# A change to a kernel

A Trainium2 kernel in raw Bass. Each change is traced through the code before it is run; then its result is given, and at the end why.

## The inputs

The reference program's inputs, by name, type and shape:

~~~text
x: float32 [8, 256, 256]
condB_tauraws: float32 [8]
cond_256: float32 [8, 64]
condB_bn2: float32 [8]
cond_1024: float32 [8, 256]
itok_B_0_2: int32 [8]
itok_B_0_6: int32 [8]
itok_B_0_63: int32 [8]
L0_cond_tau_ctx: float32 []
L0_cond_Wg: float32 [256, 512]
L0_cond_bg: float32 [256]
L0_cond_Wn1: float32 [64, 256]
L0_cond_bn1: float32 [64]
L0_cond_Wsoma: float32 [256, 256]
L0_cond_bsoma: float32 [256]
L0_cond_Wtemp: float32 [256, 256]
L0_cond_btemp: float32 [256]
L0_cond_Wout: float32 [256, 256]
L0_cond_gamma: float32 [256]
L0_cond_beta: float32 [256]
L0_attn_in_proj_w: float32 [256, 1056]
L0_attn_conv_k: float32 [4, 1, 1056]
L0_attn_conv_b: float32 [1056]
L0_attn_theta: float32 [1, 1, 32, 16, 1]
L0_attn_decay_slopes: float32 [28]
L0_attn_anchor_slopes: float32 [4]
L0_attn_score_scale: float32 [32]
L0_attn_deriv_logits: float32 [3]
L0_attn_W_re: float32 [16, 16]
L0_attn_W_im: float32 [16, 16]
L0_attn_norm_scale: float32 [32]
L0_attn_out_proj_w: float32 [512, 256]
L0_cond2_W1: float32 [256, 64]
L0_cond2_b1: float32 [64]
L0_cond2_v: float32 [64]
L0_ffn_gate_w: float32 [256, 8]
L0_ffn_ew1: float32 [8, 256, 512]
L0_ffn_ew2: float32 [8, 256, 512]
L0_ffn_ew3: float32 [8, 512, 256]
L0_ffn_sw1: float32 [256, 512]
L0_ffn_sw2: float32 [256, 512]
L0_ffn_sw3: float32 [512, 256]
L1_cond_down_w: float32 [8, 256, 128]
L1_cond_down_b: float32 [8, 128]
L1_cond_up_w: float32 [8, 128, 256]
L1_cond_up_b: float32 [8, 256]
L1_cond_ln_g: float32 [8, 256]
L1_cond_ln_b: float32 [8, 256]
L1_attn_wq: float32 [256, 256]
L1_attn_wk: float32 [256, 256]
L1_attn_wv: float32 [256, 256]
L1_attn_wo: float32 [256, 256]
L1_attn_gq: float32 [256]
L1_attn_gk: float32 [256]
L1_attn_gv: float32 [256]
L1_attn_go: float32 [256]
L1_cond2_W: float32 [64, 256, 256]
L1_cond2_b: float32 [64, 256]
L1_ffn_weight: float32 [256, 256]
L1_ffn_bias: float32 [256]
~~~

## The kernel

This version passes the check below. Parts that the changes do not touch are left out, as marked.

~~~python
from contextlib import ExitStack
import concourse.bass as bass
import numpy as np
from concourse import mybir
F32 = mybir.dt.float32
BF16 = mybir.dt.bfloat16
F16 = mybir.dt.float16
I32 = mybir.dt.int32
ACT = mybir.ActivationFunctionType
ALU = mybir.AluOpType
AX = mybir.AxisListType
P = 128
# ... lines 13 to 20 left out
HEADS_B, HD_B = 32, 16
INNER = HEADS_B * HD_B
IC = INNER // P
C_IN = 2 * INNER + HEADS_B
TAPS = 4
NE, FF = 8, 512
EXPERTS = NE + 1
FC = FF // P
BLOCKS = TILES * NS
SLOTS = 2 * BLOCKS + NE
SLOT_PAIRS = SLOTS // 2
NH, HD = 16, 16
MAGIC = 12582912.0
TWO_PI = 6.283185307179586
TWO_PI_HI = 6.28125
TWO_PI_LO = TWO_PI - TWO_PI_HI
PI_SAFE = 3.1415925
NEG = -1e30
VEC_COLS = [("tau", 1 + ND), ("deriv", 3), ("bg", DC), ("btemp", DC), ("bsoma", DC), ("gamma", DC), ("beta", DC),
            ("bn1", 1), ("bn2", 1), ("blend", DC * ND), ("conv_k", TAPS * 9), ("conv_b", 9), ("theta", IC),
            ("slope", 1), ("score_scale", 1), ("norm_re", 1), ("norm_im", 1), ("b1", 1), ("fbias", DC),
            ("eps5", 1), ("eps6", 1), ("half_pi", 1), ("zero", 1)]
VEC = {}
_at = 0
for _name, _n in VEC_COLS:
    VEC[_name] = (_at, _n)
    _at += _n
NVEC = _at
WEIGHTS = {
    "w_g": (P, (2 * DC, D)), "w_n1": (P, (DC, HID)), "w_n2": (HID, (ND,)), "w_soma": (P, (DC, D)),
    "w_temp": (P, (DC, D)), "w_out": (P, (DC, D)), "w_in": (P, (DC, C_IN)), "w_re": (P, (P,)), "w_im": (P, (P,)),
    "w_proj": (P, (IC, D)), "w_1": (P, (DC, HID)), "v_col": (HID, (1,)), "w_route": (P, (DC, NE)),
}
CONSTS = {
    "ident": (P, (P,)), "ones": (P, (1,)), "head_sum": (P, (IC, HEADS_B)),
    "pool_count": (P, (3, 2)), "dist": (HEADS_B, (S,)), "head_sel": (HEADS_B, (IC, P)),
    "causal": (P, (P,)), "expert_no": (P, (NS, NE)),
}
EARLY = ["ident", "ones", "w_n1", "w_soma", "w_g", "w_n2", "dist", "w_temp", "w_out"]
MID = ["w_in", "head_sel", "head_sum", "w_re", "w_im", "w_proj", "w_1", "v_col", "pool_count", "w_route",
       "expert_no"]
N_EARLY, N_MID = len(EARLY) + 1, len(MID) + 1
DVE_MAXIMA, DVE_SLOPES, DVE_SUMS = 4, 23, 44
ORDER_STEPS = 24
CHAIN = {"dve_1": 334, "act_1": 64, "dve_3": 212, "act_3": 98}
PAIRS = TILES // 2
class Signal:
    def __init__(self, sem, per_tile, before):
        self.sem, self.per_tile, self.before, self.given = sem, per_tile, before, 0
    def at(self, t, k, u=None):
        if u is None:
            return t * self.per_tile + (self.before + k)
        return t * (2 * self.per_tile) + (self.before + 2 * (k - 1) + u + 1)
def adaln_attention_ffn(nc, dram, out):
    with ExitStack() as ctx:
        def sb(name, shape, dt=F32):
            return ctx.enter_context(nc.sbuf_tensor(name, shape, dt))
        signals = []
        def signal(name, per_tile=1, before=0):
            signals.append((name, Signal(ctx.enter_context(nc.semaphore(name)), per_tile, before)))
            return signals[-1][1]
        def further(last, n, per_tile):
            signals.append((signals[0][0], Signal(last.sem, per_tile, last.before + n * last.per_tile)))
            return signals[-1][1]
        w = {n: sb(n, [p, *shape]) for n, (p, shape) in (WEIGHTS | CONSTS).items()}
        vecs = sb("vecs", [P, NVEC])
        def col(name, k=0, p=P):
            at = VEC[name][0] + k
            return vecs[0:p, at:at + 1]
        expert_w = sb("expert_w", [P, EXPERTS, 2 * DC * FF + FC * D])
        def up_weight(which, c, m):
            at = (which * DC + c) * FF + m * P
            return expert_w[:, 0, at:at + P]
        def down_weight(m, c):
            at = 2 * DC * FF + m * D + c * P
            return expert_w[:, 0, at:at + P]
        def routed_weight(e, at, n):
            return expert_w[:, bass.ds(e, 1), at:at + n].rearrange("p e n -> p (e n)")
        ids_row = sb("ids_row", [1, 2 * B], I32)
        kind_ids = sb("kind_ids", [P, B], I32)
        decay = sb("decay", [P, 1 + ND])
        blend = sb("blend", [P, DC, ND])
        deriv = sb("deriv_w", [P, 4])
        half_b = sb("half_b", [P, 2 * DC + 1])
        theta_turns = sb("theta_turns", [P, IC])
# ... lines 106 to 127 left out
        class Stream:
            def __init__(self, u, arena):
# ... lines 130 to 147 left out
                self.conv = [unit(2), unit(3)]
                self.p_t, self.inv_den = unit(4, 1, HEADS_B), unit(5, 1, HEADS_B)
                self.phi, self.turns, self.angle, self.sin_t, self.cos_t, self.mean_re, self.mean_im = \
                    (unit(6 + k) for k in range(7))
                self.gtanh, self.gate_s, self.yg = unit(13), unit(14), chunks(15, 4)
# ... lines 153 to 187 left out
            def bank(self, k, n=1, p=P):
                b = self.bank0 + k
                return psum[0:p, b, :] if n == 1 else psum[0:p, b:b + n, :]
# ... lines 191 to 197 left out
        streams = [Stream(0, arena_a), Stream(1, arena_b)]
# ... lines 199 to 233 left out
        dve_chain_1 = signal("dve_chain_1", CHAIN["dve_1"])
        act_chain_1 = signal("act_chain_1", CHAIN["act_1"])
        ctx_ready = signal("ctx_ready")
        pe_soma = signal("pe_soma")
        h1_ready = signal("h1_ready")
        soma_ready = signal("soma_ready")
        pe_gate = signal("pe_gate")
        gate_tanh = signal("gate_tanh")
        pe_mod = signal("pe_mod")
        mod_tanh = signal("mod_tanh")
        mod_ready = signal("mod_ready")
        pe_mod_rows = signal("pe_mod_rows", ND)
        trace_ready = signal("trace_ready", ND)
        pe_trace_used = signal("pe_trace_used", ND)
        temporal_ready = signal("temporal_ready")
        pe_temp = signal("pe_temp")
        temp_tanh = signal("temp_tanh")
        mixed_ready = signal("mixed_ready")
        pe_cond = signal("pe_cond")
        cond_stats = signal("cond_stats")
        cond_std = signal("cond_std")
        cond_norm = signal("cond_norm")
        pe_cond_t = signal("pe_cond_t")
        cond_ready = signal("cond_ready")
        pe_s = signal("pe_s")
        s_copied = signal("s_copied")
        s_clipped = signal("s_clipped")
        p_exp = signal("p_exp")
        p_ready = signal("p_ready")
        pe_val = signal("pe_val", IC)
        val_copied = signal("val_copied", IC)
        pe_zg = signal("pe_zg", IC)
        zg_copied = signal("zg_copied", IC)
        pe_p_rows = signal("pe_p_rows", IC)
        val_ready = signal("val_ready", IC)
        gconv_ready = signal("gconv_ready", IC)
        phi_ready = signal("phi_ready", IC)
# ... lines 271 to 276 stand in the diff
        pe_sq = signal("pe_sq", IC)
        pe_y = signal("pe_y", IC)
        yg_ready = signal("yg_ready", IC)
        rms_sqrt = signal("rms_sqrt")
        rms_ready = signal("rms_ready")
        pe_rms_rows = signal("pe_rms_rows")
        ynorm_ready = signal("ynorm_ready")
        pe_proj = signal("pe_proj")
        x1_ready = signal("x1_ready")
        pe_x1_rows = signal("pe_x1_rows")
        pe_score_hid = signal("pe_score_hid")
        x1_rows_ready = signal("x1_rows_ready")
        score_hid = signal("score_hid")
        pe_score = signal("pe_score")
        score_max = signal("score_max")
        pool_exp = signal("pool_exp")
        pool_p = signal("pool_p")
        pe_pool_t = signal("pe_pool_t")
        pool_t = signal("pool_t")
        pe_pool = signal("pe_pool")
        pool_ready = signal("pool_ready")
        pe_pool_rows = signal("pe_pool_rows")
        pool_rows_ready = signal("pool_rows_ready")
        pe_route = signal("pe_route")
        top_ready = signal("top_ready")
        route_exp = signal("route_exp")
        picks_ready = signal("picks_ready", 1, before=2)
        x1_stored = [signal(f"x1_stored_{u}", 48, before=16) for u in (0, 1)]
        order_in = signal("order_in", 0)
        sort_dve = signal("sort_dve", 0)
        sort_pe = signal("sort_pe", 0)
        ffn_in = [further(x_in[u], PAIRS, 32) for u in (0, 1)]
        rows_got = [signal(f"rows_got_{u}", 16) for u in (0, 1)]
        x2_stored = [further(x1_stored[u], PAIRS, 16) for u in (0, 1)]
        scattered = [signal(f"scattered_{u}", 2 * NS * 16) for u in (0, 1)]
# ... lines 312 to 339 left out
        dve_chain_3 = further(dve_chain_1, PAIRS, CHAIN["dve_3"])
        act_chain_3 = further(act_chain_1, PAIRS, CHAIN["act_3"])
# ... lines 342 to 516 left out
        def _(act):
# ... lines 518 to 532 left out
            def step(t, ins, sig=None):
                sig = sig or chain
                sig.given += 1
                ins.then_inc(sig.sem, 1)
                act.wait_ge(sig.sem, t * period(sig) + (sig.before + sig.given))
            def condition(t):
                for u, s in enumerate(streams):
                    act.wait_ge(pe_soma.sem, pe_soma.at(t, 1, u))
                    step(t, a(s.h1, s.bank(0, p=HID), ACT.Gelu, bias=col("bn1", 0, HID)), h1_ready)
                    step(t, a(s.soma[:, 0, :], s.bank(1), ACT.Gelu, bias=col("bsoma", 0)))
                    step(t, a(s.soma[:, 1, :], s.bank(2), ACT.Gelu, bias=col("bsoma", 1)), soma_ready)
                for u, s in enumerate(streams):
                    act.wait_ge(pe_gate.sem, pe_gate.at(t, 1, u))
                    step(t, a(s.gate_t[:, 0, :], s.bank(3), ACT.Tanh, bias=half_b[:, 0:1], scale=0.5))
                    step(t, a(s.gate_t[:, 1, :], s.bank(0), ACT.Tanh, bias=half_b[:, 1:2], scale=0.5), gate_tanh)
                for u, s in enumerate(streams):
                    act.wait_ge(pe_mod.sem, pe_mod.at(t, 1, u))
                    step(t, a(s.mod, s.bank(1, p=ND), ACT.Tanh, bias=half_b[0:ND, 4:5], scale=0.5), mod_tanh)
                for u, s in enumerate(streams):
                    act.wait_ge(pe_trace_used.sem, pe_trace_used.at(t, ND, u))
                    step(t, a(s.temporal[:, :, :], s.bank(0, 2), ACT.Copy), temporal_ready)
                for u, s in enumerate(streams):
                    act.wait_ge(pe_temp.sem, pe_temp.at(t, 1, u))
                    step(t, a(s.gate_t[:, 0, :], s.bank(2), ACT.Tanh, bias=half_b[:, 2:3], scale=0.5))
                    step(t, a(s.gate_t[:, 1, :], s.bank(3), ACT.Tanh, bias=half_b[:, 3:4], scale=0.5), temp_tanh)
                for u, s in enumerate(streams):
                    act.wait_ge(cond_stats.sem, cond_stats.at(t, 1, u))
                    step(t, a(s.sm(0, NS), s.stat_var, ACT.Sqrt, bias=col("eps5"), scale=0.25), cond_std)
                for u, s in enumerate(streams):
                    act.wait_ge(pe_cond_t.sem, pe_cond_t.at(t, 1, u))
                    step(t, a(s.cond[:, 0, :], s.bank(2), ACT.Identity, bias=col("beta", 0), scale=col("gamma", 0)))
                    step(t, a(s.cond[:, 1, :], s.bank(3), ACT.Identity, bias=col("beta", 1), scale=col("gamma", 1)),
                         cond_ready)
            def z_out(t, s, bank, which, chunk, copied, p=P):
                step(t, a(s.conv[which][0:p, :], s.bank(bank, p=p), ACT.Identity,
                          bias=col("conv_b", chunk, p), scale=col("conv_k", TAPS * chunk + TAPS - 1, p)))
                step(t, a(s.zpad[0:p, which, :, TAPS - 1:], s.bank(bank, p=p).rearrange("p (b n) -> p b n", b=BT),
                          ACT.Copy), copied)
            def scan_attention(t):
                for u, s in enumerate(streams):
                    act.wait_ge(pe_s.sem, pe_s.at(t, 1, u))
                    z_out(t, s, 2, 0, 8, s_copied, HEADS_B)
# ... lines 575 to 602 stand in the diff
                        step(t, a(s.cos_t, s.mean_re, ACT.Square), sq_ready)
                for u, s in enumerate(streams):
                    act.wait_ge(pe_sq.sem, pe_sq.at(t, IC, u))
                    step(t, a(s.rms_b, s.bank(3, p=HEADS_B), ACT.Sqrt, bias=col("eps5", 0, HEADS_B)), rms_sqrt)
            def pool_prompt(t):
                for u, s in enumerate(streams):
                    act.wait_ge(pe_x1_rows.sem, pe_x1_rows.at(t, 1, u))
                    step(t, a(s.x1_rows, s.token_banks(2), ACT.Copy), x1_rows_ready)
                    act.wait_ge(pe_score_hid.sem, pe_score_hid.at(t, 1, u))
                    step(t, a(s.score_h, s.bank(0, p=HID), ACT.Tanh, bias=col("b1", 0, HID)), score_hid)
                for u, s in enumerate(streams):
                    act.wait_ge(score_max.sem, score_max.at(t, 1, u))
                    for g in range(4):
                        step(t, a(s.pool_w[:, g, :], s.masked[:, g, :], ACT.Exp, bias=s.sm(8 + g, 1),
                                  accum_out=s.sm(12 + g, 1)), pool_exp if g == 3 else None)
                for u, s in enumerate(streams):
                    act.wait_ge(pe_pool_t.sem, pe_pool_t.at(t, 1, u))
                    step(t, a(s.pool_wt, s.bank(2, 2), ACT.Copy), pool_t)
                for u, s in enumerate(streams):
                    act.wait_ge(pe_pool.sem, pe_pool.at(t, 1, u))
                    step(t, a(s.pooled, s.bank(0, 2), ACT.Copy), pool_ready)
                for u, s in enumerate(streams):
                    act.wait_ge(pe_pool_rows.sem, pe_pool_rows.at(t, 1, u))
                    step(t, a(s.pooled_rows, s.token_banks(2), ACT.Copy), pool_rows_ready)
                for u, s in enumerate(streams):
                    act.wait_ge(top_ready.sem, top_ready.at(t, 1, u))
                    step(t, a(s.sm(160, NS), s.sm(160, NS), ACT.Exp), route_exp)
            def shared_expert(t):
                for n in range(2 * FC):
                    act.wait_ge(pe_up.sem, pe_up.at(t, n + 1))
                    step(t, a(act_h[n % 2], psum[:, 3 + n % 2, :], ACT.Tanh, scale=0.5), h_tanh)
            def slot_tanh_of(i, k):
                q = k % 2
                act.wait_ge(pe_slot_h.sem, pe_slot_h.at(i, k + 1))
# ... lines 637 to 720 left out
        def _(dve):
# ... lines 722 to 741 left out
            setup(v.tensor_scalar(theta_turns[:, :], vecs[:, at:at + IC], 1.0 / TWO_PI, None, ALU.mult))
# ... lines 743 to 768 left out
            setup(v.tensor_scalar(w["w_re"][:, :], w["w_re"][:, :], col("norm_re"), 0.5, ALU.mult, ALU.mult))
            setup(v.tensor_scalar(w["w_im"][:, :], w["w_im"][:, :], col("norm_im"), 0.5, ALU.mult, ALU.mult))
# ... lines 771 to 807 left out
            def step(t, ins, sig=None, wait=True):
                sig = sig or chain
                sig.given += 1
                ins.then_inc(sig.sem, 1)
                at = (sig.sem, t * period(sig) + (sig.before + sig.given))
                if wait:
                    dve.wait_ge(*at)
                return at
            def averages(t, dst, src, decay_col, last):
                for c in range(DC):
                    for b in range(BT):
                        tokens = slice(b * S, (b + 1) * S)
                        end = (c, b) == (DC - 1, BT - 1)
                        step(t, v.tensor_tensor_scan(dst[:, c, tokens], decay_col.broadcast_to([P, S]), src[:, c, tokens],
                                                     0.0, ALU.mult, ALU.add), last if end else None, wait=end)
            def row_stats(t, s, rows, last):
                for k in range(NS):
                    step(t, v.bn_stats(s.sm(32 + 6 * k, 6), rows[:, k, :]), wait=k == NS - 1)
                step(t, v.memset(s.sm(620, 1), 0.0), wait=False)
                for k in range(NS):
                    end = k == NS - 1
                    step(t, v.bn_aggr(s.sm(24 + 2 * k, 2), s.sm(32 + 6 * k, 6)), last if end else None, wait=end)
            def condition(t):
# ... lines 831 to 833 left out
                for u, s in enumerate(streams):
                    dve.wait_ge(gate_tanh.sem, gate_tanh.at(t, 1, u))
                    step(t, v.scalar_tensor_tensor(s.gated, s.gate_t, 1.0, s.x, ALU.add, ALU.mult), wait=False)
# ... lines 837 to 839 left out
                for d in range(ND):
                    for u, s in enumerate(streams):
                        dve.wait_ge(pe_mod_rows.sem, pe_mod_rows.at(t, d + 1, u))
                        for c in range(DC):
                            step(t, v.scalar_tensor_tensor(s.scaled[d % 2][:, c, :], s.gated[:, c, :], blend[:, c, d:d + 1],
                                                           s.bank(2 + d % 2), ALU.mult, ALU.mult), wait=c == DC - 1)
# ... lines 846 to 854 left out
                for u, s in enumerate(streams):
# ... lines 856 to 858 left out
                    for k in range(NS):
                        end = k == NS - 1
                        step(t, v.tensor_scalar(s.cond_rows[:, k, :], s.token_banks(0)[:, k, :], s.stat[:, k, 0:1],
                                                s.sm(4 + k, 1), ALU.subtract, ALU.mult), cond_norm if end else None, wait=end)
            def tap(t, s, which, chunk, p, j, last):
                acc = s.conv[which][0:p, :].rearrange("p (b n) -> p b n", b=BT)
                return step(t, v.scalar_tensor_tensor(acc, s.zpad[0:p, which, :, j:j + S],
                                                      col("conv_k", TAPS * chunk + j, p), acc, ALU.mult, ALU.add),
                            last if j == TAPS - 2 else None, wait=False)
            def scan_attention(t):
                one = w["ones"][:, 0:1]
                done = [None, None]
                for j in range(TAPS - 1):
                    for u, s in enumerate(streams):
                        if j:
                            dve.wait_ge(*done[u])
                        else:
                            dve.wait_ge(s_copied.sem, s_copied.at(t, 1, u))
                        done[u] = tap(t, s, 0, 8, HEADS_B, j, None)
                for u, s in enumerate(streams):
                    raw = s.conv[0][0:HEADS_B, :]
                    dve.wait_ge(*done[u])
                    done[u] = step(t, v.tensor_scalar(raw, raw, col("score_scale", 0, HEADS_B), 20.0, ALU.mult, ALU.min),
                                   wait=False)
                for u, s in enumerate(streams):
                    raw = s.conv[0][0:HEADS_B, :]
                    dve.wait_ge(*done[u])
                    step(t, v.tensor_scalar(raw, raw, -20.0, None, ALU.max), s_clipped, wait=False)
                for u, s in enumerate(streams):
                    dve.wait_ge(p_exp.sem, p_exp.at(t, 1, u))
                    by_batch = s.p_t.rearrange("p (b n) -> p b n", b=BT)
                    step(t, v.tensor_tensor(by_batch, by_batch, time_w[:, None, :].broadcast_to([HEADS_B, BT, S]), ALU.mult))
                    for b in range(BT):
                        tokens = slice(b * S, (b + 1) * S)
                        step(t, v.tensor_tensor_scan(s.inv_den[:, tokens], one[0:HEADS_B, :].broadcast_to([HEADS_B, S]),
# ... lines 894 to 900 stand in the diff
                        for j in range(TAPS - 1):
                            for which, chunk, last in ((0, c, val_ready), (1, IC + c, gconv_ready)):
                                if j:
                                    dve.wait_ge(*done[which])
# ... lines 905 to 910 stand in the diff
                        done[u] = step(t, round_to_even(s.turns, s.turns), wait=False)
                    for part in (TWO_PI_HI, TWO_PI_LO):
                        for u, s in enumerate(streams):
                            dve.wait_ge(*done[u])
                            done[u] = step(t, v.scalar_tensor_tensor(s.phi, s.turns, -part, s.phi, ALU.mult, ALU.add),
                                           wait=False)
                    for u, s in enumerate(streams):
                        dve.wait_ge(*done[u])
                        step(t, v.tensor_scalar(s.angle, s.phi, PI_SAFE, -PI_SAFE, ALU.min, ALU.max), angle_ready, wait=False)
                    for u, s in enumerate(streams):
                        dve.wait_ge(linear_ready.sem, linear_ready.at(t, c + 1, u))
                        done[u] = step(t, v.tensor_tensor(s.turns, s.turns, s.conv[0], ALU.mult), wait=False)
                    for u, s in enumerate(streams):
                        dve.wait_ge(pe_p_rows.sem, pe_p_rows.at(t, c + 1, u))
                        dve.wait_ge(*done[u])
# ... lines 926 to 932 stand in the diff
                        weighed = [step(t, v.tensor_tensor(part, s.phi, part, ALU.mult), wait=False)
                                   for part in (s.cos_t, s.sin_t)]
                        summed = []
                        for mean, part, at in ((s.mean_re, s.cos_t, weighed[0]), (s.mean_im, s.sin_t, weighed[1])):
                            dve.wait_ge(*at)
                            for b in range(BT):
                                tokens = slice(b * S, (b + 1) * S)
                                at = step(t, v.tensor_tensor_scan(mean[:, tokens], one.broadcast_to([P, S]), part[:, tokens],
                                                                  0.0, ALU.mult, ALU.add), wait=False)
                            summed.append(at)
                        for mean, at in zip((s.mean_re, s.mean_im), summed):
# ... lines 944 to 952 stand in the diff
                for u, s in enumerate(streams):
                    dve.wait_ge(pe_rms_rows.sem, pe_rms_rows.at(t, 1, u))
                    step(t, v.tensor_tensor(s.yg, s.yg, s.bank(0, 4), ALU.mult), ynorm_ready)
                for u, s in enumerate(streams):
                    dve.wait_ge(pe_proj.sem, pe_proj.at(t, 1, u))
                    step(t, v.tensor_tensor(s.x, s.x, s.bank(0, 2), ALU.add), x1_ready)
            def pool_prompt(t):
                for u, s in enumerate(streams):
                    now = s.sm(600, 3 * BT)
                    step(t, v.tensor_copy(now.rearrange("p (b k) -> p b k", b=BT), kind[:, bass.ds((t * 2 + u) * BT, BT), :]))
                for u, s in enumerate(streams):
                    for b in range(BT):
                        cnt = s.sm(56 + 2 * b, 2)
                        step(t, v.tensor_scalar(cnt, w["pool_count"][:, 0, :], s.sm(600 + 3 * b, 1), None, ALU.mult))
                        for k in (1, 2):
                            step(t, v.scalar_tensor_tensor(cnt, w["pool_count"][:, k, :], s.sm(600 + 3 * b + k, 1), cnt,
                                                           ALU.mult, ALU.add))
                for u, s in enumerate(streams):
                    dve.wait_ge(pe_score.sem, pe_score.at(t, 1, u))
                    for b in range(BT):
                        dst = s.masked[:, 2 * b:2 * b + 2, :]
                        for k in range(3):
                            src = s.bank(1)[:, b * S:(b + 1) * S][:, None, :].broadcast_to([P, 2, S]) if k == 0 else dst
                            step(t, v.scalar_tensor_tensor(dst, pool_mask[:, k, :, :], s.sm(600 + 3 * b + k, 1), src,
                                                           ALU.mult, ALU.add))
                    step(t, v.tensor_reduce(out=s.sm(8, 4), in_=s.masked, axis=AX.X, op=ALU.max, negate=True), score_max)
                for u, s in enumerate(streams):
                    dve.wait_ge(pool_exp.sem, pool_exp.at(t, 1, u))
                    step(t, v.tensor_tensor(s.sm(12, 4), s.sm(12, 4), s.sm(56, 4), ALU.mult))
                    step(t, v.reciprocal(s.sm(12, 4), s.sm(12, 4)))
                    for g in range(4):
                        step(t, v.tensor_scalar(s.pool_w[:, g, :], s.pool_w[:, g, :], s.sm(12 + g, 1), None, ALU.mult),
                             pool_p if g == 3 else None)
            def route(t):
# ... lines 987 to 1082 left out
            def picked(t):
# ... lines 1084 to 1087 left out
                for u, s in enumerate(streams):
                    dve.wait_ge(gathered[u].sem, gathered[u].at(t, 2 * NS * 16))
                    for c in range(2):
                        for k in range(NS):
                            row, share, end = s.picked[0][:, k, :], s.sm(608 + NS * c + k, 1), k == NS - 1
                            if c == 0:
                                step(t, v.tensor_scalar(row, row, share, None, ALU.mult), wait=end)
                            else:
                                step(t, v.scalar_tensor_tensor(row, s.picked[1][:, k, :], share, row, ALU.mult, ALU.add),
                                     picked_sum if end else None, wait=end)
# ... lines 1098 to 1101 left out
            def adapter(t):
# ... lines 1103 to 1105 left out
                for u, s in enumerate(streams):
                    dve.wait_ge(adapt_std.sem, adapt_std.at(t, 1, u))
                    step(t, v.reciprocal(s.sm(4, NS), s.sm(0, NS)))
                    for k in range(NS):
                        step(t, v.tensor_scalar(s.attn_in[:, k, :], s.token_banks(1)[:, k, :], s.stat[:, k, 0:1],
                                                s.sm(4 + k, 1), ALU.subtract, ALU.mult), wait=k == NS - 1)
# ... lines 1112 to 1128 left out
            def diagonals(t, s, at, last):
                for k in range(NS):
                    end = k == NS - 1
                    step(t, v.tensor_scalar(s.row_diag[:, k, :], w["ident"][:, :], s.sm(at + k, 1), None, ALU.mult),
                         last if end else None, wait=end)
            def attention(t):
# ... lines 1135 to 1155 left out
                for u, s in enumerate(streams):
                    dve.wait_ge(pe_v.sem, pe_v.at(t, 1, u))
                    for k in range(NS):
                        end = k == NS - 1
                        step(t, v.tensor_scalar(s.v_rows[:, k, :], s.token_banks(2)[:, k, :], s.sm(232 + k, 1), None,
                                                ALU.mult), v_ready if end else None, wait=end)
# ... lines 1162 to 1205 left out
                for u, s in enumerate(streams):
                    dve.wait_ge(scale_ready.sem, scale_ready.at(t, 2, u))
                    dve.wait_ge(pe_o.sem, pe_o.at(t, 1, u))
                    step(t, v.tensor_tensor(s.f8_a[:, 0, :], s.bank(3), s.yscale_b, ALU.mult), wait=False)
                    step(t, v.tensor_tensor(s.f8_a[:, 1, :], s.bank(0), s.yscale_b, ALU.mult))
                    step(t, v.tensor_tensor(s.x, s.x, s.f8_a, ALU.add), x3_ready)
            def last_ffn(t):
                for u, s in enumerate(streams):
                    dve.wait_ge(pe_cat.sem, pe_cat.at(t, 1, u))
                    for c in range(DC):
                        for b in range(BT):
                            tokens = slice(b * S, (b + 1) * S)
                            step(t, v.tensor_scalar(s.f8_a[:, c, tokens], s.bank(1 + c)[:, tokens], s.cat_b[:, b, c:c + 1],
                                                    None, ALU.add), wait=(c, b) == (DC - 1, BT - 1))
# ... lines 1220 to 1224 left out
                for u, s in enumerate(streams):
                    dve.wait_ge(half_ready.sem, half_ready.at(t, 1, u))
                    for c in range(DC):
                        end = c == DC - 1
                        step(t, v.scalar_tensor_tensor(s.out_t[:, c, :], s.half_t[:, c, :], col("fbias", c), s.x[:, c, :],
                                                       ALU.add, ALU.add), out_ready if end else None, wait=end)
# ... lines 1231 to 1253 left out
        def _(pe):
            mm = nc.tensor.matmul
            def add_up(dst, pairs):
                for k, (lhs, rhs) in enumerate(pairs):
                    ins = mm(dst, lhs, rhs, start=k == 0, stop=k == len(pairs) - 1)
                return ins
# ... lines 1260 to 1264 left out
            def condition(t):
                for u, s in enumerate(streams):
                    pe.wait_ge(x_in[u].sem, x_in[u].at(t, 16))
                    pe.wait_ge(picks_ready.sem, picks_ready.at(t, 0, u))
                    add_up(s.bank(0, p=HID), [(w["w_n1"][:, c, :], s.x[:, c, :]) for c in range(DC)])
                    for e in range(DC):
                        ins = add_up(s.bank(1 + e), [(w["w_soma"][:, c, e * P:(e + 1) * P], s.x[:, c, :]) for c in range(DC)])
                    ins.then_inc(pe_soma.sem, 1)
                for u, s in enumerate(streams):
                    pe.wait_ge(ctx_ready.sem, ctx_ready.at(t, 1, u))
                    pe.wait_ge(h1_ready.sem, h1_ready.at(t, 1, u))
                    for e, bank in ((0, 3), (1, 0)):
# ... lines 1277 to 1279 left out
                        ins = add_up(s.bank(bank), [(w["w_g"][:, c, cols], s.x[:, c, :]) for c in range(DC)]
# ... lines 1281 to 1296 left out
                                     skip_group_check=True)
                        ins.then_inc(pe_trace_used.sem, 1)
                        if d + 2 < ND:
                            mod_rows(s, d + 2)
                for u, s in enumerate(streams):
                    pe.wait_ge(temporal_ready.sem, temporal_ready.at(t, 1, u))
                    for e in range(DC):
                        ins = add_up(s.bank(2 + e),
                                     [(w["w_temp"][:, c, e * P:(e + 1) * P], s.temporal[:, c, :]) for c in range(DC)])
                    ins.then_inc(pe_temp.sem, 1)
                for u, s in enumerate(streams):
                    pe.wait_ge(mixed_ready.sem, mixed_ready.at(t, 1, u))
                    for k in range(NS):
                        ins = add_up(s.token_banks(0)[:, k, :],
                                     [(s.gate_t[:, c, k * P:(k + 1) * P], w["w_out"][:, c, :]) for c in range(DC)])
                    ins.then_inc(pe_cond.sem, 1)
                for u, s in enumerate(streams):
                    pe.wait_ge(cond_norm.sem, cond_norm.at(t, 1, u))
                    for c in range(DC):
                        for k in range(NS):
                            ins = nc.tensor.transpose(s.bank(2 + c)[:, k * P:(k + 1) * P],
                                                      s.cond_rows[:, k, c * P:(c + 1) * P], w["ident"][:, :])
                    ins.then_inc(pe_cond_t.sem, 1)
            def scan_attention(t):
                def z_part(s, bank, at, width, done):
                    add_up(s.bank(bank, p=width), [(w["w_in"][:, c, at:at + width], s.cond[:, c, :]) for c in range(DC)]) \
                        .then_inc(done.sem, 1)
                def head_rows(s, bank, c, src):
                    return mm(s.bank(bank), w["head_sel"][:, c, :], src, start=True, stop=True)
                for u, s in enumerate(streams):
                    pe.wait_ge(cond_ready.sem, cond_ready.at(t, 1, u))
                    z_part(s, 2, 2 * INNER, HEADS_B, pe_s)
                    z_part(s, 0, 0, P, pe_val)
                    z_part(s, 1, INNER, P, pe_zg)
                for c in range(IC):
# ... lines 1332 to 1355 stand in the diff
                        ins = head_rows(s, c, c, s.rms_b)
                    ins.then_inc(pe_rms_rows.sem, 1)
                for u, s in enumerate(streams):
                    pe.wait_ge(ynorm_ready.sem, ynorm_ready.at(t, 1, u))
                    for e in range(DC):
                        ins = add_up(s.bank(e), [(w["w_proj"][:, c, e * P:(e + 1) * P], s.yg[:, c, :]) for c in range(IC)])
                    ins.then_inc(pe_proj.sem, 1)
            def pool_prompt(t):
                for u, s in enumerate(streams):
                    pe.wait_ge(x1_ready.sem, x1_ready.at(t, 1, u))
                    for k in range(NS):
                        for c in range(DC):
                            ins = nc.tensor.transpose(s.token_banks(2)[:, k, c * P:(c + 1) * P],
                                                      s.x[:, c, k * P:(k + 1) * P], w["ident"][:, :])
                    ins.then_inc(pe_x1_rows.sem, 1)
                    add_up(s.bank(0, p=HID), [(w["w_1"][:, c, :], s.x[:, c, :]) for c in range(DC)]) \
                        .then_inc(pe_score_hid.sem, 1)
                for u, s in enumerate(streams):
                    pe.wait_ge(score_hid.sem, score_hid.at(t, 1, u))
                    mm(s.bank(1), w["v_col"][:, 0:1].broadcast_to([HID, P]), s.score_h, start=True, stop=True) \
                        .then_inc(pe_score.sem, 1)
                for u, s in enumerate(streams):
                    pe.wait_ge(pool_p.sem, pool_p.at(t, 1, u))
                    for b in range(BT):
                        for l in range(2):
                            for j in range(2):
                                at = l * S + j * P
                                ins = nc.tensor.transpose(s.bank(2 + b)[:, at:at + P],
                                                          s.pool_w[:, 2 * b + j, l * P:(l + 1) * P], w["ident"][:, :])
                    ins.then_inc(pe_pool_t.sem, 1)
                for u, s in enumerate(streams):
                    pe.wait_ge(pool_t.sem, pool_t.at(t, 1, u))
                    for c in range(DC):
                        for b in range(BT):
                            ins = add_up(s.bank(c)[:, b * S:(b + 1) * S],
# ... lines 1391 to 1393 left out
                    for k in range(NS):
                        b, at = k // 2, (k % 2) * P
                        ins = add_up(s.token_banks(2)[:, k, :],
# ... lines 1397 to 1399 left out
                for u, s in enumerate(streams):
                    pe.wait_ge(pool_ready.sem, pool_ready.at(t, 1, u))
                    for k in range(NS):
                        ins = add_up(s.bank(0)[:, k * NE:(k + 1) * NE],
# ... lines 1404 to 1411 left out
            def shared_expert(t):
                for u in (0, 1):
                    x = pooled_in[u]
                    pe.wait_ge(ffn_in[u].sem, ffn_in[u].at(t, 32))
                    for m in range(FC):
# ... lines 1417 to 1419 left out
                        add_up(psum[:, 3 + n % 2, :], [(up_weight(0, c, m), x[:, c, :]) for c in range(DC)])
                        if n >= 2:
                            pe.wait_ge(g_ready.sem, g_ready.at(t, n - 1))
                        add_up(psum[:, 5 + n % 2, :], [(up_weight(1, c, m), x[:, c, :]) for c in range(DC)]) \
# ... lines 1424 to 1426 left out
                    for c, bank in ((0, 0), (1, 7)):
                        ins = add_up(psum[:, bank, :], [(down_weight(m, c), g_buf[:, m, :]) for m in range(FC)])
# ... lines 1429 to 1435 left out
            def slot_up(i, k, which, done):
# ... lines 1437 to 1439 left out
                add_up(psum[:, 2 * which + k % 2, :],
# ... lines 1441 to 1448 left out
            def slot_down(i, k):
# ... lines 1450 to 1452 left out
                add_up(psum[:, 6, 0:D],
# ... lines 1454 to 1471 left out
            def adapter(t):
                for u, s in enumerate(streams):
                    pe.wait_ge(x2_whole.sem, x2_whole.at(t, 1, u))
                    pe.wait_ge(own_in[u].sem, own_in[u].at(t, 8 * BT * 16))
                    for b in range(BT):
                        tokens = slice(b * S, (b + 1) * S)
                        ins = add_up(s.bank(0)[:, tokens], [(s.adapt_down[:, b, c, :], s.x[:, c, tokens]) for c in range(DC)])
# ... lines 1479 to 1498 left out
            def attention(t):
                for g in range(3):
# ... lines 1501 to 1511 left out
                    for u, s in enumerate(streams):
# ... lines 1513 to 1515 left out
                        if g < 2:
                            for k in range(4):
                                ins = add_up(s.bank(k), [(tern_qk[:, g, c, k * P:(k + 1) * P], s.int_tt[:, c, :])
                                                         for c in range(DC)])
                            ins.then_inc((pe_q, pe_k)[g].sem, 1)
                        else:
                            for k in range(NS):
                                ins = add_up(s.token_banks(2)[:, k, :],
# ... lines 1524 to 1582 left out
                for u, s in enumerate(streams):
                    pe.wait_ge(int_t.sem, int_t.at(t, 4, u))
                    for e, bank in ((0, 3), (1, 0)):
                        ins = add_up(s.bank(bank), [(tern_vo[:, 1, c, e * P:(e + 1) * P], s.y_tt[:, c, :]) for c in range(DC)])
                    ins.then_inc(pe_o.sem, 1)
            def last_ffn(t):
                for u, s in enumerate(streams):
                    pe.wait_ge(x3_ready.sem, x3_ready.at(t, 1, u))
                    for e in range(DC):
                        for b in range(BT):
                            tokens = slice(b * S, (b + 1) * S)
                            ins = add_up(s.bank(1 + e)[:, tokens],
                                         [(s.cat_w[:, b, c, e * P:(e + 1) * P], s.x[:, c, tokens]) for c in range(DC)])
                    ins.then_inc(pe_cat.sem, 1)
                for u, s in enumerate(streams):
                    pe.wait_ge(f8_ready.sem, f8_ready.at(t, 1, u))
                    for e in range(DC):
                        ins = add_up(s.bank(2 + e), [(f8_w[:, c, e * P:(e + 1) * P], s.f8_q[:, c, :]) for c in range(DC)])
# ... lines 1601 to 1630 left out
def setup_arrays(inputs):
# ... lines 1632 to 1638 left out
        at, n = VEC[name]
# ... lines 1640 to 1656 left out
    put("theta", chunk_cols(f["L0_attn_theta"].reshape(-1), IC))
# ... lines 1658 to 1671 left out
    a = {
# ... lines 1673 to 1676 left out
        "w_re": block_diagonal(f["L0_attn_W_re"]), "w_im": block_diagonal(f["L0_attn_W_im"]),
        "w_proj": rows(f["L0_attn_out_proj_w"], IC), "w_1": rows(f["L0_cond2_W1"], DC),
# ... lines 1679 to 1700 left out
    head = np.arange(INNER) // HD_B
    sel = (np.arange(HEADS_B)[:, None] == head[None, :]).astype(np.float32)
    a["head_sel"] = sel.reshape(HEADS_B, IC, P)
    a["head_sum"] = sel.T.reshape(IC, P, HEADS_B).transpose(1, 0, 2) / np.float32(2 * HD_B)
# ... lines 1705 to 1729 left out
~~~

## The check

Each version is built for the chip and then run in the instruction-level simulator with its race detector on. The run must end, and the outputs must be finite and agree with the reference within bounds. A version can fail by a data race, a semaphore race, a deadlock, NaN or inf, wrong values, a read of memory that it has not written, or a refusal by the build. The simulator fills memory that was never written with NaN and refuses most reads of bytes that still belong to an earlier tile.

## Change 1, to the kernel above

~~~diff
--- before.py
+++ after.py
@@ -271,6 +271,7 @@
         gtanh_ready = signal("gtanh_ready", IC)
         angle_ready = signal("angle_ready", IC)
         linear_ready = signal("linear_ready", IC)
+        gate_ready = signal("gate_ready", IC)
         trig_ready = signal("trig_ready", IC)
         mean_ready = signal("mean_ready", IC)
         sq_ready = signal("sq_ready", IC)
@@ -575,28 +576,34 @@
                 for u, s in enumerate(streams):
                     act.wait_ge(s_clipped.sem, s_clipped.at(t, 1, u))
                     step(t, a(s.p_t, s.conv[0][0:HEADS_B, :], ACT.Exp), p_exp)
+                for u, s in enumerate(streams):
+                    act.wait_ge(p_ready.sem, p_ready.at(t, 1, u))
+                    act.wait_ge(pe_val.sem, pe_val.at(t, 1, u))
+                    z_out(t, s, 0, 0, 0, val_copied)
+                    act.wait_ge(pe_zg.sem, pe_zg.at(t, 1, u))
+                    z_out(t, s, 1, 1, IC, zg_copied)
                 for c in range(IC):
-                    for u, s in enumerate(streams):
-                        if c == 0:
-                            act.wait_ge(p_ready.sem, p_ready.at(t, 1, u))
-                        else:
-                            act.wait_ge(yg_ready.sem, yg_ready.at(t, c, u))
-                        act.wait_ge(pe_val.sem, pe_val.at(t, c + 1, u))
-                        z_out(t, s, 0, 0, c, val_copied)
-                        act.wait_ge(pe_zg.sem, pe_zg.at(t, c + 1, u))
-                        z_out(t, s, 1, 1, IC + c, zg_copied)
                     for u, s in enumerate(streams):
                         act.wait_ge(val_ready.sem, val_ready.at(t, c + 1, u))
                         step(t, a(s.turns, s.conv[0], ACT.Identity, bias=col("zero"), scale=theta_turns[:, c:c + 1]))
                         step(t, a(s.phi, s.conv[0], ACT.Identity, bias=col("zero"), scale=col("theta", c)), phi_ready)
+                    for u, s in enumerate(streams):
                         act.wait_ge(gconv_ready.sem, gconv_ready.at(t, c + 1, u))
                         step(t, a(s.gtanh, s.conv[1], ACT.Tanh, scale=0.5), gtanh_ready)
                     for u, s in enumerate(streams):
                         act.wait_ge(angle_ready.sem, angle_ready.at(t, c + 1, u))
                         step(t, a(s.turns, s.conv[0], ACT.Identity, bias=deriv[:, 1:2], scale=deriv[:, 3:4]), linear_ready)
+                        if c:
+                            act.wait_ge(pe_sq.sem, pe_sq.at(t, c, u))
                         step(t, a(s.sin_t, s.angle, ACT.Sin))
                         step(t, a(s.angle, s.angle, ACT.Abs))
                         step(t, a(s.cos_t, s.angle, ACT.Sin, bias=col("half_pi"), scale=-1.0), trig_ready)
+                    if c + 1 < IC:
+                        for u, s in enumerate(streams):
+                            act.wait_ge(pe_val.sem, pe_val.at(t, c + 2, u))
+                            z_out(t, s, 2, 0, c + 1, val_copied)
+                        for u, s in enumerate(streams):
+                            z_out(t, s, 1, 1, IC + c + 1, zg_copied)
                     for u, s in enumerate(streams):
                         act.wait_ge(mean_ready.sem, mean_ready.at(t, c + 1, u))
                         step(t, a(s.sin_t, s.mean_im, ACT.Square))
@@ -894,7 +901,7 @@
                                                      s.p_t[:, tokens], 0.0, ALU.mult, ALU.add), wait=b == BT - 1)
                     step(t, v.tensor_scalar(s.inv_den, s.inv_den, 1e-4, None, ALU.max))
                     step(t, v.reciprocal(s.inv_den, s.inv_den), p_ready)
-                for c in range(IC):
+                def convolutions(c):
                     for u, s in enumerate(streams):
                         done = [None, None]
                         dve.wait_ge(val_copied.sem, val_copied.at(t, c + 1, u))
@@ -905,6 +912,8 @@
                                 elif which:
                                     dve.wait_ge(zg_copied.sem, zg_copied.at(t, c + 1, u))
                                 done[which] = tap(t, s, which, chunk, P, j, last)
+                convolutions(0)
+                for c in range(IC):
                     done = [None, None]
                     for u, s in enumerate(streams):
                         dve.wait_ge(phi_ready.sem, phi_ready.at(t, c + 1, u))
@@ -926,7 +935,8 @@
                         done[u] = step(t, v.scalar_tensor_tensor(s.phi, s.turns, deriv[:, 0:1], s.bank(2), ALU.add, ALU.mult),
                                        wait=False)
                         dve.wait_ge(gtanh_ready.sem, gtanh_ready.at(t, c + 1, u))
-                        step(t, v.scalar_tensor_tensor(s.gate_s, s.gtanh, 1.0, s.conv[1], ALU.add, ALU.mult), wait=False)
+                        step(t, v.scalar_tensor_tensor(s.gate_s, s.gtanh, 1.0, s.conv[1], ALU.add, ALU.mult), gate_ready,
+                             wait=False)
                     for u, s in enumerate(streams):
                         dve.wait_ge(*done[u])
                         dve.wait_ge(trig_ready.sem, trig_ready.at(t, c + 1, u))
@@ -944,9 +954,11 @@
                             dve.wait_ge(*at)
                             step(t, v.tensor_tensor(mean, mean, s.bank(0), ALU.mult), mean_ready if mean is s.mean_im else None,
                                  wait=False)
+                    if c + 1 < IC:
+                        convolutions(c + 1)
                     for u, s in enumerate(streams):
                         dve.wait_ge(pe_y.sem, pe_y.at(t, c + 1, u))
-                        step(t, v.tensor_tensor(s.yg[:, c, :], s.bank(1), s.gate_s, ALU.mult), yg_ready, wait=False)
+                        step(t, v.tensor_tensor(s.yg[:, c, :], s.bank(0), s.gate_s, ALU.mult), yg_ready, wait=False)
                 for u, s in enumerate(streams):
                     dve.wait_ge(rms_sqrt.sem, rms_sqrt.at(t, 1, u))
                     step(t, v.reciprocal(s.rms_b, s.rms_b), rms_ready)
@@ -1332,24 +1344,28 @@
                     for u, s in enumerate(streams):
                         if c == 0:
                             pe.wait_ge(p_ready.sem, p_ready.at(t, 1, u))
+                        pe.wait_ge(val_copied.sem, val_copied.at(t, c + 1, u))
                         head_rows(s, 2, c, s.p_t)
-                        pe.wait_ge(val_copied.sem, val_copied.at(t, c + 1, u))
+                        if c:
+                            pe.wait_ge(yg_ready.sem, yg_ready.at(t, c, u))
                         head_rows(s, 0, c, s.inv_den).then_inc(pe_p_rows.sem, 1)
-                    for u, s in enumerate(streams):
-                        pe.wait_ge(zg_copied.sem, zg_copied.at(t, c + 1, u))
+                    if c + 1 < IC:
+                        for u, s in enumerate(streams):
+                            pe.wait_ge(zg_copied.sem, zg_copied.at(t, c + 1, u))
+                            z_part(s, 1, INNER + (c + 1) * P, P, pe_zg)
+                        for u, s in enumerate(streams):
+                            pe.wait_ge(gate_ready.sem, gate_ready.at(t, c + 1, u))
+                            z_part(s, 2, (c + 1) * P, P, pe_val)
+                    for u, s in enumerate(streams):
                         pe.wait_ge(mean_ready.sem, mean_ready.at(t, c + 1, u))
-                        add_up(s.bank(1), [(w["w_re"][:, :], s.mean_re), (w["w_im"][:, :], s.mean_im)]) \
+                        add_up(s.bank(0), [(w["w_re"][:, :], s.mean_re), (w["w_im"][:, :], s.mean_im)]) \
                             .then_inc(pe_y.sem, 1)
-                        if c + 1 < IC:
-                            z_part(s, 0, (c + 1) * P, P, pe_val)
+                    for u, s in enumerate(streams):
                         pe.wait_ge(sq_ready.sem, sq_ready.at(t, c + 1, u))
                         for k, part in enumerate((s.cos_t, s.sin_t)):
                             ins = mm(s.bank(3, p=HEADS_B), w["head_sum"][:, c, :], part, start=c == 0 and k == 0,
                                      stop=c == IC - 1 and k == 1, skip_group_check=True)
                         ins.then_inc(pe_sq.sem, 1)
-                        pe.wait_ge(yg_ready.sem, yg_ready.at(t, c + 1, u))
-                        if c + 1 < IC:
-                            z_part(s, 1, INNER + (c + 1) * P, P, pe_zg)
                 for u, s in enumerate(streams):
                     pe.wait_ge(rms_ready.sem, rms_ready.at(t, 1, u))
                     for c in range(IC):
~~~

### Trace

1. Inventory, in diff order.
- Signals: adds semaphore `gate_ready`, IC = 4 per stream.
- ScalarE: hoists the first `z_out` pair; splits the gconv loop; adds a `pe_sq` wait before `sin_t`; issues next-chunk `z_out` from banks 2 and 1 before `mean_ready`; drops the `yg_ready` waits.
- VectorE: taps become `convolutions(c)`, run for c+1 before `yg`; the gate step signals `gate_ready` instead of the default; `yg` reads bank 0.
- TensorE: `val_copied` now precedes the bank 2 write; `yg_ready` gates the bank 0 write; `z_part` goes to banks 1 and 2 earlier; y goes to bank 0; `pe_sq` gets its own loop; the `yg_ready(c+1)` wait goes.

2. Signal arithmetic: `at(t,k,u)` gives 2(k-1)+u+1 inside a pair. `gate_ready` is raised c outer, u inner: values 1,2 for c=0, 5,6 for c=2, 7,8 for c=3. The wait `gate_ready.at(t, c + 1, u)` asks for 1,2 at c=0 and 5,6 at c=2; c=3 has no wait. The order agrees with the formula.

3. Bank 2. First trip: `pe_s` output is read before `s_copied`, and `p_ready` follows it, so `head_rows(s,2,0,p_t)` is clear. VectorE reads bank 2 in the `s.phi` step, then runs the gate step. TensorE waits on `gate_ready` before `z_part(s,2,...)`. VectorE is strict FIFO and the next instruction drains its predecessor, so a completed gate step covers the phi read. ScalarE reads bank 2 after `pe_val`, and TensorE waits `val_copied.at(t,c+1,u)` before the next head rows. Closed for c=1, 2 and 3 by those waits.

4. Bank 0. At c=0 `val_copied` covers the ScalarE read. VectorE reads the inverse denominator in the two mean multiplies; the later one raises `mean_ready`, and TensorE waits for it before y. VectorE reads y from bank 0 after `pe_y`; `yg_ready.at(t,c,u)` precedes the next inverse-denominator write. At the last trip the deleted wait leaves `yg_ready` value 8 unwaited. The reciprocal raising `rms_ready` stands behind those `yg` steps in the VectorE FIFO, and TensorE waits for it before writing banks 0 to 3. `pe_rms_rows` then returns to VectorE before it rereads `yg`, so this ordering holds.

5. Could ScalarE read bank 1 early, with no `pe_zg` wait for c+1? TensorE issues both `z_part(...pe_zg)` before both `pe_val` parts, and matmuls complete in program order. ScalarE waits both streams' `pe_val` before the first bank 1 read. The unused wait costs nothing.

6. Overwriting `conv` and `zpad`. The new `z_out` writes `conv[0]` after `pe_val(c+2)`, which depends on `gate_ready(c+1)`. The `turns*conv[0]` read was waited through `done[u]` before phi, ahead of the gate step. `conv[1]` is read by that gate step itself. Taps on both `zpad` halves ended before `val_ready` and `gconv_ready`. The new loop waits for both streams before any `conv[1]` write.

7. `sin_t`, `cos_t`: the squares of chunk c are read by TensorE until `pe_sq`; `if c: act.wait_ge(pe_sq.sem, pe_sq.at(t, c, u))` stands before the next `ACT.Sin`. At c=1 that is value 1 or 2, at c=3 value 5 or 6. `gate_s` for c+1 is written after VectorE waited `pe_p_rows` for that chunk, which TensorE raises behind its `yg_ready` wait for `yg` c. `mean_re` for c+1 is written after VectorE waited `pe_y(c)`, and after `trig_ready(c+1)`, which ScalarE raises behind its squares.

8. Is there a cycle within one chunk? VectorE gives `gate_ready` 1,2 and `mean_ready` before `convolutions(1)` waits for `val_copied` 3,4. TensorE needs only `zg_copied` 1,2 and `gate_ready` 1,2 to produce both `z_part`s. ScalarE copies them before waiting on `mean_ready`. TensorE then makes y, VectorE makes `yg`, and chunk 1 head rows proceed. At c=3 no next part is requested. No cycle inside pair 0.

9. Chain accounting. `sig = sig or chain` makes every unsignalled step raise the chain, `wait=False` included. `further(dve_chain_1, PAIRS, CHAIN["dve_3"])` starts phase 3 at PAIRS * `CHAIN["dve_1"]`, so the constant counts increments per pair.
- ScalarE as control: condition 8; scan `z_out` 2; per chunk and stream 2 from `z_out`, then turns, sin, abs and one square, 6 * 8 = 48; pooling exps 6. Sum 64, equal to `"act_1": 64`. The rearrangement leaves it 64, so these constants are exact per-pair counts.

10. VectorE. Chain steps of the old scan per chunk and pair: taps 8, rounding 2, reductions 4, turns product 2, phi 2, gate 2, weights 4, scans 8, mean_re 2: 34, or 136 for four chunks. The new gate step carries `gate_ready`, leaving 32 and 128. Every other VectorE hunk keeps its number of steps. The chain therefore loses 2 * IC = 8 increments per pair, while `"dve_1": 334` is untouched. Parts of the condition and route code are left out, so the full 334 cannot be added up; but a passing kernel needs the base count exact, because too many makes later waits pass early and too few leaves them unmet.

11. Consequence: pair 0 yields 326. Its own waits use `sig.given`, traced with the shorter list, and are met. In pair 1 the k-th chain wait is for 334 + k, while the semaphore can hold only 326 + k: the first waited step stands eight short. VectorE blocks on its own completed step and no later VectorE increment can come. TILES and `period` are left out; were PAIRS 1, the first phase 3 chain wait would start from the same base 334 and meet the same shortage. TensorE then stops on a VectorE signal, and ScalarE on a TensorE signal, `pe_trace_used`.

12. Weighing. The buffer and bank moves close; the riskiest, `z_part` into bank 2, is closed by `gate_ready`. The eight-increment shortage is certain on every schedule. An unseen assertion on `given` could stop the build first, but no printed line shows one. The forecast is a hang in which VectorE waits on `dve_chain_1` past the first pair.

Verdict before the run: it deadlocks (chance of passing: 5 in 100).

### Result

The version deadlocked.

~~~text
DeadlockException: Deadlock detected!
simulate(): machine quiescent with 22 timeline(s) still parked — deadlock:
  Core 0: DVE waits for an instruction of its own.
  The program has branches, so an instruction said to be still to come may never run.
  Core 0: DVE is stuck at I-2319 (TensorScalarPtr, kernel.py:828): dve_chain_1 (Sem115) is 336 and must be >= 344. DVE I-2282 (TensorScalarPtr, kernel.py:828) adds 1 on each pass of its loop, and DVE is stuck in that loop at I-2319; 537 more instructions wo
~~~

## Trying a fix

Steps 10 and 11 found this fault. The message's `dve_chain_1` value 336 is 326 + 10, and its required 344 is 334 + 10: the tenth chain step of the next pair, eight short. The message is cut after "537 more instructions wo".

~~~diff
--- before.py
+++ after.py
@@ -63,5 +63,5 @@
 DVE_MAXIMA, DVE_SLOPES, DVE_SUMS = 4, 23, 44
 ORDER_STEPS = 24
-CHAIN = {"dve_1": 334, "act_1": 64, "dve_3": 212, "act_3": 98}
+CHAIN = {"dve_1": 326, "act_1": 64, "dve_3": 212, "act_3": 98}
 PAIRS = TILES // 2
 class Signal:
~~~

With 326 per pair, the tenth chain wait of the next pair asks for 336, the value reached. `further(dve_chain_1, PAIRS, CHAIN["dve_1"])` moves the phase 3 base by the same constant, and `act_1` stays 64. The remaining risk is a race that the hang hid in the moved banks or in `gate_ready`, or a left-out line that repeats 334. The printed orderings close, so passing is likely. Chance of passing: 91 in 100.

The patched version passed the check.

The patched version passed, so the hang is gone and no race, deadlock or wrong value stood behind it in the simulator; it was not run on a chip. The patch cures the fault, adds no order and keeps all of change 1. Raising `chain` in the gate step again would also balance the count, but would take `gate_ready` from that step. The forecast's "tenth chain wait" should read tenth chain step: steps with `wait=False` count too. The forecast also misquotes the phase 3 line: the code has `further(dve_chain_1, PAIRS, CHAIN["dve_3"])`, and the base moves with the patched constant because `further` adds `n * last.per_tile`, where `last.per_tile` is `CHAIN["dve_1"]`.

## Why change 1 failed

The rule comes from the code: `step` waits for `t * period(sig) + (sig.before + sig.given)`, so the per-trip constant has to equal the increments that one trip gives on the chain. Before the change the hand-kept 334 matched them. Pair 0 passes with any constant, because its base is 0. A chip would be harmed too: the semaphore cannot reach the value, so the engine would hang there (not run).

The trace in hindsight. Steps 9 to 11 decided it. The run of the patched version settles the doubt of step 10, whose full 334 rested on left-out lines: with 8 taken off, the check passes. That of step 12 about an unseen assertion is settled as well: the failing version was built and simulated.

Step 11 speaks of "the k-th chain wait"; k counts chain steps, and those with `wait=False` raise the chain without waiting. Step 3 gives a false reason: "the next instruction drains its predecessor". The Trainium skill's VectorE page says that a next op that is not held starts earlier. What is left for the bank 2 read is the strict FIFO queue order, and the patched version passed with that same order.

To carry over. When an edit adds or removes a step, or moves its increment to another semaphore, in a kernel whose loop waits use a hand-written count per trip, recount the increments that one trip gives on each semaphore touched and compare them with its constant; the first trip alone will not show a mismatch.
